# A change to a kernel

A Trainium2 kernel in raw Bass. Each change is traced through the code before it is run; then its result is given, and at the end why.

## The inputs

From the reference program:

~~~python
kernel_name = 'mk_decoder_preln_d2_seqx_r8_7d42bb'
~~~

The reference program's inputs, by name, type and shape:

~~~text
x: float32 [2, 512, 128]
ctx_1024: float32 [2, 77, 128]
L0_attn_Wq: float32 [128, 128]
L0_attn_bq: float32 [128]
L0_attn_Wk: float32 [128, 128]
L0_attn_bk: float32 [128]
L0_attn_Wv: float32 [128, 128]
L0_attn_bv: float32 [128]
L0_attn_Wo: float32 [128, 128]
L0_attn_bo: float32 [128]
L0_attn_sample_idx: int32 [256]
L0_xattn_Wq: float32 [128, 128]
L0_xattn_bq: float32 [128]
L0_xattn_Wk: float32 [128, 128]
L0_xattn_bk: float32 [128]
L0_xattn_Wv: float32 [128, 128]
L0_xattn_bv: float32 [128]
L0_xattn_Wo: float32 [128, 128]
L0_xattn_bo: float32 [128]
L0_ffn_router_weight: float32 [16, 128]
L0_ffn_e_bias: float32 [16]
L0_ffn_gate_w: float32 [16, 64, 128]
L0_ffn_up_w: float32 [16, 64, 128]
L0_ffn_down_w: float32 [16, 128, 64]
L0_ffn_sh_gate_w: float32 [128, 128]
L0_ffn_sh_up_w: float32 [128, 128]
L0_ffn_sh_down_w: float32 [128, 128]
L1_attn_w_r: float32 [128, 128]
L1_attn_w_k: float32 [128, 128]
L1_attn_w_v: float32 [128, 128]
L1_attn_w_g: float32 [128, 128]
L1_attn_w_o: float32 [128, 128]
L1_attn_time_maa_k: float32 [128]
L1_attn_time_maa_v: float32 [128]
L1_attn_time_maa_r: float32 [128]
L1_attn_time_maa_g: float32 [128]
L1_attn_time_decay: float32 [16]
L1_attn_time_faaaa: float32 [16]
L1_attn_ln_g: float32 [128]
L1_attn_ln_b: float32 [128]
L1_xattn_W_q: float32 [128, 128]
L1_xattn_b_q: float32 [128]
L1_xattn_W_k: float32 [128, 128]
L1_xattn_b_k: float32 [128]
L1_xattn_W_v: float32 [128, 128]
L1_xattn_b_v: float32 [128]
L1_xattn_W_o: float32 [128, 128]
L1_xattn_b_o: float32 [128]
L1_ffn_router_w: float32 [4, 128]
L1_ffn_rn_g: float32 [128]
L1_ffn_rn_b: float32 [128]
L1_ffn_w1: float32 [4, 128, 256]
L1_ffn_ln_g: float32 [4, 256]
L1_ffn_ln_b: float32 [4, 256]
L1_ffn_w2: float32 [4, 256, 128]
L1_ffn_on_g: float32 [128]
L1_ffn_on_b: float32 [128]
~~~

## The kernel

This version passes the check below. Parts that the changes do not touch are left out, as marked.

~~~python
from contextlib import ExitStack
import concourse.bass as bass
from concourse import mybir
ALU = mybir.AluOpType
ACT = mybir.ActivationFunctionType
AXX = mybir.AxisListType.X
F32 = mybir.dt.float32
BF16 = mybir.dt.bfloat16
F32R = mybir.dt.float32r
I32 = mybir.dt.int32
U32 = mybir.dt.uint32
P = 128
D = 128
B, S = 2, 512
T = B * S
NT = T // P
CB = S // P
# ... lines 18 to 21 left out
G = H // 4
# ... lines 23 to 30 left out
NM = 9
# ... lines 32 to 35 left out
COLS = ["a_bq", "a_bk", "x0_bq", "x0_bk", "x1_bq", "x1_bk", "maa_k", "maa_v", "maa_r", "maa_g",
        "td", "rn_g", "rn_b", "hn_g", "hn_b"]
COL = {n: i for i, n in enumerate(COLS)}
NCOL = len(COLS) + 16
# ... lines 40 to 44 left out
def build(nc, x, sidx, consts, small, selx, bdx, cols, rows, wa, wb, ctxt, wm, rw, wr, tdrow, urow, w1, w2, rwf, ebias, out):
    with ExitStack() as ctx:
        def sb(name, shape, dt=F32):
            return ctx.enter_context(nc.sbuf_tensor(name, shape, dt))
        made = {}
        def s(name):
            if name not in made:
                made[name] = ctx.enter_context(nc.semaphore(name))
            return made[name]
        ps = ctx.enter_context(nc.psum_tensor("ps", [P, 8, 512], F32))
# ... lines 55 to 66 left out
        colsb = sb("colsb", [P, NCOL])
# ... lines 68 to 70 left out
        wm_sb = sb("wm_sb", [P, 3 * NM * P])
# ... lines 72 to 81 left out
        def col(n):
            return colsb[:, COL[n]:COL[n] + 1]
        def row(n):
            return rowsb[:, ROW[n] * P:(ROW[n] + 1) * P]
        def w(n):
            for names, t in ((WA, wa_sb), (WB, wb_sb), (WR, wr_sb)):
                if n in names:
                    i = names.index(n)
                    return t[:, i * P:(i + 1) * P]
        x_tm = sb("x_tm", [P, NT, D])
        xn_tm = sb("xn_tm", [P, NT, D])
        xnT = sb("xnT", [P, B, S + 1])
        KT = sb("KT", [P, B, S])
        V_tm = sb("V_tm", [P, NT, D])
        attnT = sb("attnT", [P, B, S])
# ... lines 97 to 108 left out
        Qh_f, Qh = sb2("Qh", [P, B, S])
        Ql_f, Ql = sb2("Ql", [P, B, S])
        Qp_f, Qp = sb2("Qp", [P, G, T])
# ... lines 112 to 122 left out
        mneg = sb("mneg", [P, B, S], F32R)
# ... lines 124 to 133 left out
        def xnchunk(c):
            return xnT[:, c // CB, 1 + (c % CB) * P:1 + (c % CB + 1) * P]
# ... lines 136 to 172 left out
        QTx = Qh_f
        NPT = 12
        PTx = [aux[:, i * S:(i + 1) * S] for i in range(8)] + [big[:, 4096 + i * S:4096 + (i + 1) * S] for i in range(4)]
        rsx = big[:, 6144:6656]
        NAT_BANK = ((0, 2, 6, 0, 2, 6, 0, 2), (6, 4, 6, 4, 6, 4, 6, 4))
# ... lines 178 to 186 left out
        rank = sb("rank", [P, NT, E])
        den = sb("den", [P, NT])
        comb = bd_f[:, 2560:3584].rearrange("p (c q n) -> p c q n", c=NT, q=4)
        combT = aux[:, 3072:4096].rearrange("p (b n) -> p b n", b=B)
        pairsel = sb("pairsel", [P, 2 * P])
        hs = [Qp_f[:, i // 2, (i % 2) * S:(i % 2 + 1) * S] for i in range(8)] + [bd_f[:, 0:S]] + \
# ... lines 193 to 200 stand in the diff
        Rw = aux[:, 0:1024].rearrange("p (b n) -> p b n", b=B)
        Ktm = aux[:, 1024:2048].rearrange("p (c n) -> p c n", c=NT)
        GT = aux[:, 2048:3072].rearrange("p (b n) -> p b n", b=B)
        Vx = big[:, 0:4096].rearrange("p (i h n) -> p i h n", i=2, h=H)
        gv = sb("gv", [P, B, CB * H])
        gn = sb("gn", [P, B, CB * H])
# ... lines 207 to 213 left out
        hn = [t.rearrange("p (c n) -> p c n", n=FE * FH) for t in
              (big[:, 0:4096], Wtab[:, :, :].rearrange("p h n -> p (h n)"),
               Qp_f[:, :, :].rearrange("p g t -> p (g t)")[:, 0:2 * FE * FH])]
# ... lines 217 to 232 left out
        def _(sp):
# ... lines 234 to 240 left out
            sp.dma_start(colsb[:, :], cols).then_inc(s("in_attn"), 16)
# ... lines 242 to 251 left out
            sp.dma_start(wr_sb[:, :], wr).then_inc(s("in_last"), 16)
            sp.dma_start(rw_sb[:, E:E + FE], rwf).then_inc(s("in_last"), 16)
            sp.wait_ge(s("x_up"), NT)
            sp.dma_start(sel_sb, selx).then_inc(s("in_sel"), 16)
            for b in range(B):
                sp.wait_ge(s(f"dn_ps{b}"), NM)
# ... lines 258 to 263 left out
        def wait_x(eng, k, c):
            if k == 0:
                eng.wait_ge(s(f"x_in{c // CB}"), 16)
            else:
                eng.wait_ge(s("x_up"), NT * (k - 1) + c + 1)
        @block.tensor
        def _(pe):
            mm, tr = nc.tensor.matmul, nc.tensor.transpose
            def keep_warm(n, bank):
                for _ in range(n):
                    mm(ps[:, bank, :], const16[:, 0:P], const16[:, 0:512], start=True, stop=True)
            def turn_batch(k, b, bank):
                for j in range(CB):
                    pe.wait_ge(s("xn"), NT * k + CB * b + j + 1)
                    i = tr(ps[:, bank, j * P:(j + 1) * P], xn_tm[:, CB * b + j, :], ident)
                i.then_inc(s("xnT_ps"), 1)
            def ln_transpose(k, sem="xn", out_sem="xnT_ps", bank=6):
                for b in range(B):
                    for j in range(CB):
                        pe.wait_ge(s(sem), NT * k + CB * b + j + 1)
                        i = tr(ps[:, bank + b, j * P:(j + 1) * P], xn_tm[:, CB * b + j, :], ident)
                    i.then_inc(s(out_sem), 1)
            pe.wait_ge(s("filled"), 1)
            keep_warm(24, 0)
            pe.wait_ge(s("in_first"), 16 * 3)
            ln_transpose(0)
# ... lines 290 to 298 left out
            for b in range(B):
                pe.wait_ge(s("xnT"), b + 1)
                mm(ps[:, 4 + b, :], w("a_q"), xnT[:, b, 1:S + 1], start=True, stop=True).then_inc(s("a_q_ps"), 1)
            for b in range(B):
                mm(ps[:, b, :], w("a_k"), xnT[:, b, 1:S + 1], start=True, stop=True).then_inc(s("a_k_ps"), 1)
# ... lines 304 to 308 left out
            def pre_groups():
                for i, (l, kind) in enumerate(PRE_ORDER):
# ... lines 311 to 393 left out
            for b in range(B):
                for c in range(CB):
                    mm(ps[:, 2, b * P:(b + 1) * P], inv_s, V_tm[:, CB * b + c, :], start=(c == 0), stop=(c == CB - 1))
                for c in range(CB):
                    i = mm(ps[:, 2, 256 + b:257 + b], V_tm[:, CB * b + c, :], inv_s[:, 0:1], start=(c == 0),
# ... lines 399 to 411 left out
            for n in range(NG + 3):
# ... lines 413 to 427 left out
                if 0 <= m < NG:
# ... lines 429 to 431 left out
                    for c in range(CB):
                        i = mm(ps[:, 4 + m % 2, 0:32], PTa[:, m % 2, c * P:(c + 1) * P],
                               V_tm[:, CB * b + c, 32 * g:32 * g + 32], start=(c == 0), stop=(c == CB - 1))
# ... lines 435 to 448 left out
            def context(l, k):
                L = f"x{l}"
                keep_warm(8, 2)
                ln_transpose(k)
                keep_warm(3, 2)
                for b in range(B):
                    pe.wait_ge(s("xnT"), 2 * k + b + 1)
                    mm(ps[:, 4 + b, :], w(f"{L}_q"), xnT[:, b, 1:S + 1], start=True, stop=True).then_inc(s("x_q_ps"), 1)
# ... lines 457 to 459 left out
                def natural(b, r):
                    j, u = r // 2, r % 2
                    bank, done = NAT_BANK[b][r], 16 * l + 8 * b
# ... lines 463 to 473 left out
                    for v in range(2):
                        rows = slice(32 * (2 * u + v), 32 * (2 * u + v) + 32)
                        mm(ps[:, bank + v, 0:4 * NC], QTx[rows, b, j * P:(j + 1) * P], Kbd[rows, l, b, 0:4 * NC],
# ... lines 477 to 534 left out
                    if c < 2:
                        values(0, c + 1)
                values(1, 0)
                values(1, 1)
                output_half(0, 0)
                output_half(0, 1)
# ... lines 541 to 546 stand in the diff
                b, i = n // NM, n % NM
                g, u = GU_BANK[moe_pair(n)]
                pe.wait_ge(s("xnT"), 2 * 2 + b + 1 if n < 5 else 2 * 2 + 2)
                if n >= 6:
                    pe.wait_ge(s("m_h1"), n - 2)
                elif n in (2, 3, 4):
                    pe.wait_ge(s("m_h1"), n - 1)
                mm(ps[:, g, :], wm_sb[:, i * P:(i + 1) * P], xnT[:, b, 1:S + 1], start=True,
                   stop=True).then_inc(s("g_ps"), 1)
                mm(ps[:, u, :], wm_sb[:, (NM + i) * P:(NM + i + 1) * P], xnT[:, b, 1:S + 1], start=True,
# ... lines 557 to 567 left out
            def down(b, i):
                n = NM * b + i
                if i < NM - 1:
                    pe.wait_ge(s("m_h2"), b * (NM - 1) + i + 1)
                else:
                    pe.wait_ge(s("m_h1"), NM * B)
                for c in range(CB):
                    r = mm(ps[:, 6 + b, c * P:(c + 1) * P], hs[n][:, c * P:(c + 1) * P],
                           wm_sb[:, (2 * NM + i) * P:(2 * NM + i + 1) * P], start=(i == NM - 1 and c == 0),
                           stop=(i == NM - 2), skip_group_check=True)
                r.then_inc(s(f"dn_ps{b}"), 1)
            keep_warm(6, 2)
            output_half(1, 0)
            turn_batch(2, 0, 3)
# ... lines 582 to 587 left out
            turn_batch(2, 1, 7)
            gate_up(4)
            pe.wait_ge(s("xnT"), 2 * 2 + 2)
# ... lines 591 to 601 left out
            for n in range(13, B * NM):
# ... lines 603 to 606 left out
            down(0, NM - 1)
            for i in range(3):
                down(0, i)
            for m in range(4, 8):
                expand(m)
            for i in range(3, 7):
                down(0, i)
            for m in range(8, 12):
                expand(m)
            down(0, 7)
            down(1, NM - 1)
            for i in range(3):
# ... lines 619 to 664 stand in the diff
                pe.wait_ge(s("r_kt"), b + 1)
                for q in range(4):
                    rows = slice(32 * q, 32 * q + 32)
                    if c >= 1:
                        pe.wait_ge(s("r_p"), 4 * (c - 1) + q + 1)
                    mm(ps[:, q, :], KTr[rows, b, ts], Rbd[rows, b, :, ts], start=True, stop=True).then_inc(s("r_s_ps"), 1)
            def r_state(c):
                if c % CB < CB - 1:
                    pe.wait_ge(s("r_kv"), 2 * (c // CB) + 2)
                    pe.wait_ge(s("r_vt"), c // CB + 1)
                    if c >= 1:
                        pe.wait_ge(s("um"), c - c // CB)
                    mm(ps[:, 5, 0:P], Ktm[:, c, :], V_tm[:, c, :], start=True, stop=True).then_inc(s("u_st_ps"), 1)
# ... lines 678 to 704 left out
                           ident, start=True, stop=True)
                i.then_inc(s("r_sp_ps"), 1)
            def r_output(b):
                pe.wait_ge(s("r_yg"), b + 1)
                pe.wait_ge(s("r_g"), B)
                pe.wait_ge(s("um"), B * (CB - 1))
# ... lines 711 to 723 stand in the diff
                    r_out(c - 1)
                if c == 1:
                    r_project_rows(1)
                if c in (2, 3):
                    r_project_g(c - 2)
                if c < NT:
# ... lines 730 to 741 left out
            def f_hidden(c):
                pe.wait_ge(s("xnT"), 2 * 5 + c // CB + 1)
# ... lines 744 to 775 left out
            keep_warm(6, 2)
            output_half(1, 0)
            turn_batch(5, 0, 3)
# ... lines 779 to 783 left out
            turn_batch(5, 1, 5)
            f_hidden(3)
            pe.wait_ge(s("rwgb"), 2)
            pe.wait_ge(s("xnT"), 2 * 5 + 2)
# ... lines 788 to 802 left out
        def _(act):
            A = nc.scalar.activation
            def copy_batch(k, b, bank):
                act.wait_ge(s("xnT_ps"), 2 * k + b + 1)
                A(xnT[:, b, 1:S + 1], ps[:, bank, :], ACT.Copy).then_inc(s("xnT"), 1)
            def ln_copy(k):
                for b in range(B):
                    if k == 0 and b == 0:
                        act.wait_ge(s("filled"), 2)
                    act.wait_ge(s("xnT_ps"), 2 * k + b + 1)
                    A(xnT[:, b, 1:S + 1], ps[:, 6 + b, :], ACT.Copy).then_inc(s("xnT"), 1)
            ln_copy(0)
            for b in range(B):
                act.wait_ge(s("xsamp_ps"), b + 1)
                A(xsamp[:, b, :], ps[:, b, 0:NS], ACT.Copy).then_inc(s("xsamp"), 1)
            act.wait_ge(s("in_attn"), 16 * 3)
            for b in range(B):
                act.wait_ge(s("ks_ps"), b + 1)
                A(KsT[:, b, :], ps[:, 2 + b, 0:NS], ACT.Identity, bias=col("a_bk")).then_inc(s("ks"), 1)
            for b in range(B):
                act.wait_ge(s("ks"), b + 1)
                A(Ksh[:, b, :], KsT[:, b, :], ACT.Copy).then_inc(s("ksh"), 1)
            for b in range(B):
                act.wait_ge(s("a_q_ps"), b + 1)
                A(QT[:, b, :], ps[:, 4 + b, :], ACT.Identity, bias=col("a_bq")).then_inc(s("a_q"), 1)
                act.wait_ge(s("a_q"), b + 1)
                A(Qh[:, b, :], QT[:, b, :], ACT.Copy).then_inc(s("a_qh"), 1)
            act.wait_ge(s("in_first"), 16 * 3)
            def key_blocks(m):
                act.wait_ge(s("a_kp_ps"), m + 1)
                for v in range(2):
# ... lines 834 to 836 left out
                    for j in range(4):
                        i = A(bda[:, u % 4, j, :], ps[:, 7, v * NS:(v + 1) * NS], ACT.Copy, scale=quad[:, j:j + 1])
                    i.then_inc(s("a_bd"), 1)
            def query_rows(m):
                act.wait_ge(s("a_pk_ps"), m + 1)
                A(Qp[:, m % G, (m // G) * S:(m // G + 1) * S], ps[:, 6, :], ACT.Copy).then_inc(s("a_qp"), 1)
            key_blocks(0)
            query_rows(0)
            for b in range(B):
                act.wait_ge(s("a_k_ps"), b + 1)
                A(KT[:, b, :], ps[:, b, :], ACT.Identity, bias=col("a_bk")).then_inc(s("a_k"), 1)
            def pre_copies():
                for i, (l, kind) in enumerate(PRE_ORDER):
                    act.wait_ge(s("pre_ps"), i + 1)
                    if kind == "k":
                        act.wait_ge(s("bkm"), 2)
                        src = ps[:, 6, 0:B * NCP].rearrange("p (b n) -> p b n", b=B)[:, :, 0:NC]
                        for j in range(4):
                            r = A(Kbd[:, l, :, j * NC:(j + 1) * NC], src, ACT.Identity, scale=gm[:, j:j + 1], bias=bkm[:, l, j:j + 1])
                    else:
                        r = A(Vst[0:CW, l, kind, :, :], ps[0:CW, 6, 0:3 * P].rearrange("p (c n) -> p c n", c=3), ACT.Copy)
# ... lines 858 to 860 left out
            for n in range(B * G * CB):
# ... lines 862 to 868 left out
                elif n in QROWS_AT:
                    b = QROWS_AT.index(n)
                    act.wait_ge(s("a_qt_ps"), b + 1)
                    A(Qh[:, b, :], ps[:, 6, :], ACT.Copy).then_inc(s("a_qth"), 1)
                if n == 5:
                    act.wait_ge(s("in_ctx"), 16 * 9)
                    A(lamr[:, :], tdr[:, :], ACT.Exp).then_inc(s("lam"), 1)
                    A(lamc[:, 0:1], col("td"), ACT.Exp).then_inc(s("lam"), 1)
                if n == 13:
                    act.wait_ge(s("lam_ok"), 4)
                    A(rpow[:, :], trow, ACT.Exp, scale=lamc[:, 1:2]).then_inc(s("tabs"), 1)
                    A(kpow[:, :], lamr[:, :], ACT.Exp, scale=ncol).then_inc(s("tabs"), 1)
                    A(w128, lamc[:, 1:2], ACT.Exp, scale=float(P)).then_inc(s("tabs"), 1)
                if n == 21:
                    act.wait_ge(s("gap"), 1)
# ... lines 884 to 889 stand in the diff
            for n in range(B * G + 1):
                if n < B * G:
                    act.wait_ge(s("nb"), n + 1)
                    if n >= 2:
                        act.wait_ge(s("pta_ps"), n - 1)
                    A(Pa[:, n % 2, :], ps[:, n % 2, :], ACT.Exp, bias=nb[:, n:n + 1], scale=ASCALE,
                      accum_out=rsum[:, n:n + 1]).then_inc(s("a_exp"), 1)
                m = n - 1
                if m >= 0:
# ... lines 899 to 901 left out
                    A(PTa[:, m % 2, :], ps[:, 2 + m % 2, :], ACT.Copy).then_inc(s("pta"), 1)
            for b in range(B):
                act.wait_ge(s("ao_ps"), b + 1)
                A(attnT[:, b, :], ps[:, 6 + b, :], ACT.Identity, bias=Vmc[:, b:b + 1]).then_inc(s("a_at"), 1)
            def context(l, k):
                L = f"x{l}"
                ln_copy(k)
                for b in range(B):
                    act.wait_ge(s("x_q_ps"), 2 * l + b + 1)
                    A(QTx[:, b, :], ps[:, 4 + b, :], ACT.Identity, bias=col(f"{L}_bq")).then_inc(s("x_qt"), 1)
                def negative_max(b):
                    act.wait_ge(s("x_mt_ps"), 2 * l + b + 1)
                    A(mneg[:, b, :], ps[:, MAX_BANK[b], :], ACT.Copy, scale=-1.0).then_inc(s("x_mneg"), 1)
                if l == 0:
                    act.wait_ge(s("in_sel"), 16)
                    for q in range(4):
                        i = A(pairsel[32 * q:32 * q + E, :].rearrange("p (v n) -> p v n", v=2),
                              sel_sb[0:E, :].rearrange("p (v q n) -> p v q n", v=2, q=4)[:, :, q, :], ACT.Copy)
                    i.then_inc(s("selx"), 1)
                negative_max(0)
                for n in range(24):
# ... lines 923 to 926 left out
                    A(PTx[n % NPT][0:CW, :], ps[0:CW, n % 4, :], ACT.Exp, scale=ASCALE).then_inc(s("x_exp"), 1)
# ... lines 928 to 934 left out
            copy_batch(2, 0, 3)
            for n in range(4):
                silu(n)
            copy_batch(2, 1, 7)
            silu(4)
            act.wait_ge(s("rl_ps"), 1)
            A(sg[:, :, :].rearrange("p c e -> p (c e)"), ps[:, 4, 0:NT * E], ACT.Exp, scale=-1.0).then_inc(s("m_en"), 1)
            for n in range(5, 13):
                silu(n)
            for b in range(B):
                act.wait_ge(s("cT_ps"), b + 1)
# ... lines 946 to 952 stand in the diff
                for j in range(4):
                    i = A(Rbd[:, b, j, ts], ps[:, 4, ts], ACT.Copy, scale=gm[:, j:j + 1])
                i.then_inc(s("rbd"), 1)
            def r_keys(b):
                act.wait_ge(s("r_pj_ps"), 4 * b + 2)
# ... lines 958 to 964 stand in the diff
                A(GT[:, b, :], ps[:, 4, :], ACT.Silu).then_inc(s("r_g"), 1)
            def r_sum(b):
                act.wait_ge(s("y_ps"), 4 * CB * (b + 1))
                A(yc[:, b, :], ps[:, 6 + b, :], ACT.Copy).then_inc(s("r_y"), 1)
            def r_deviation(b):
                act.wait_ge(s("r_var"), b + 1)
                A(gn[:, b, :], gv[:, b, :], ACT.Sqrt).then_inc(s("r_sd"), 1)
            act.wait_ge(s("in_last"), 16 * 2)
            A(rwgb[:, 0:FE], rw_sb[:, E:E + FE], ACT.Copy, scale=col("rn_g")).then_inc(s("rwgb"), 1)
            A(rwgb[:, FE:2 * FE], rw_sb[:, E:E + FE], ACT.Copy, scale=col("rn_b")).then_inc(s("rwgb"), 1)
            act.wait_ge(s("gm"), 1)
            r_blocks(0, 0)
# ... lines 977 to 982 stand in the diff
            r_values(1)
            r_gates(0)
            r_gates(1)
            r_sum(0)
            r_deviation(0)
# ... lines 988 to 990 left out
            copy_batch(5, 0, 3)
            copy_batch(5, 1, 5)
            def f_norm(c):
                act.wait_ge(s("f_st"), c + 1)
                for e in range(FE - 1):
                    if e == 2:
                        act.wait_ge(s("f_hv"), c + 1)
                    A(hn[c][:, e * FH:(e + 1) * FH], ps[:, HB[c % 3] + e // 2, (e % 2) * FH:(e % 2 + 1) * FH],
                      ACT.Identity, scale=frs[:, c, e:e + 1], bias=fnm[:, c, e:e + 1]).then_inc(s("f_hn"), 1)
            def f_relu(b, q):
# ... lines 1001 to 1003 left out
                A(hidT[:, q, :], ps[:, 4 + (8 * b + q) % 2, :], ACT.Relu, scale=colsb[:, len(COLS) + q:len(COLS) + q + 1],
                  bias=colsb[:, len(COLS) + 8 + q:len(COLS) + 9 + q]).then_inc(s("f_hT"), 1)
# ... lines 1006 to 1018 left out
        def _(dve):
# ... lines 1020 to 1025 left out
            def ln_stats(k, b):
                cs = range(CB * b, CB * b + CB)
                for c in cs:
                    wait_x(dve, k, c)
                    i = V.bn_stats(st[:, c, :], x_tm[:, c, :])
                link(i)
                for c in cs:
                    i = V.bn_aggr(mv[:, c, :], st[:, c, :])
                link(i)
                V.tensor_scalar(veps[:, CB * b:CB * b + CB], mv[:, CB * b:CB * b + CB, 1], 1e-5, None,
                                ALU.add).then_inc(s("veps"), 1)
            def ln_norm(k, b):
                dve.wait_ge(s("rstd"), 2 * k + b + 1)
                for c in range(CB * b, CB * b + CB):
                    V.tensor_scalar(xn_tm[:, c, :], x_tm[:, c, :], mv[:, c, 0:1], rstd[:, c:c + 1],
                                    ALU.subtract, ALU.mult).then_inc(s("xn"), 1)
            def add_residual(bank, b, sem, ops):
                dve.wait_ge(s(ops), b + 1)
                cs = slice(CB * b, CB * b + CB)
                V.tensor_tensor(x_tm[:, cs, :], ps[:, bank, :].rearrange("p (c d) -> p c d", c=CB), x_tm[:, cs, :],
                                ALU.add).then_inc(s(sem), CB)
            ln_stats(0, 0)
            dve.wait_ge(s("in_first"), 16 * 3)
            V.tensor_reduce(gm[:, :], hmask.rearrange("p (g j) -> p j g", g=G), AXX, ALU.add).then_inc(s("gm"), 1)
            dve.wait_ge(s("gm"), 1)
            V.tensor_copy(indT[:, 0:4 * NC].rearrange("p (j n) -> p j n", j=4),
                          gm[:, :].unsqueeze(2).broadcast_to([P, 4, NC])).then_inc(s("gm"), 1)
# ... lines 1053 to 1056 left out
            ln_stats(0, 1)
            ln_norm(0, 0)
            ln_norm(0, 1)
            for b in range(B):
                dve.wait_ge(s("ksh"), b + 1)
                V.tensor_tensor(Ksl[:, b, :], KsT[:, b, :], Ksh[:, b, :].bitcast(F32), ALU.subtract).then_inc(s("ksl"), 1)
            for b in range(B):
                dve.wait_ge(s("a_qh"), b + 1)
                V.tensor_tensor(Ql[:, b, :], QT[:, b, :], Qh[:, b, :].bitcast(F32), ALU.subtract).then_inc(s("a_ql"), 1)
            dve.wait_ge(s("in_attn"), 16 * 3)
            for l in range(2):
                V.tensor_scalar(bkm[:, l, :], gm[:, :], col(f"x{l}_bk"), None, ALU.mult).then_inc(s("bkm"), 1)
            for b in range(B):
                dve.wait_ge(s("a_v_ps"), b + 1)
                V.tensor_tensor(V_tm[:, CB * b:CB * b + CB, :], ps[:, 2 + b, :].rearrange("p (c d) -> p c d", c=CB),
                                row("a_bv").unsqueeze(1).broadcast_to([P, CB, D]), ALU.add).then_inc(s("a_v"), 1)
# ... lines 1073 to 1075 left out
            for n in range(B * G * CB):
# ... lines 1077 to 1083 left out
                if n - 2 in QROWS_AT:
                    q = QROWS_AT.index(n - 2)
                    dve.wait_ge(s("a_qth"), q + 1)
                    V.tensor_tensor(Ql[:, q, :], ps[:, 6, :], Qh[:, q, :].bitcast(F32), ALU.subtract).then_inc(s("a_qtl"), 1)
            dve.wait_ge(s("mx"), 4 * NT)
            dve.wait_ge(s("mean_ps"), 1)
            V.tensor_tensor(Mx[:, :, :, :], Mx[:, :, :, :],
                            ps[:, 7, 0:NT * H].rearrange("p (b c h) -> p c b h", b=B, c=CB), ALU.subtract).then_inc(s("m"), 1)
# ... lines 1092 to 1102 left out
            for b in range(B):
                V.tensor_tensor(diag[b].rearrange("p (h n) -> p h n", h=H), idxf[:, :].unsqueeze(1).broadcast_to([32, H, SLOTS]),
                                ident[0:32, H * b:H * (b + 1)].unsqueeze(2).broadcast_to([32, H, SLOTS]),
# ... lines 1106 to 1117 left out
            for b in range(B):
# ... lines 1119 to 1121 left out
                V.scalar_tensor_tensor(out=Qbd[:, b, :, :], in0=ps[:, 2 + b, :].rearrange("p (h n) -> p h n", h=H),
                                       scalar=col("a_bq"), in1=hmask.unsqueeze(2).broadcast_to([P, H, SLOTS]),
                                       op0=ALU.add, op1=ALU.mult).then_inc(s("qbd"), 1)
            for n in range(B * G + 2):
# ... lines 1126 to 1132 left out
                if m >= 0:
# ... lines 1134 to 1138 left out
                    link(V.scalar_tensor_tensor(out=dgt[:, m, :], in0=ps[:, 4 + m % 2, 0:32], scalar=rinv[:, m:m + 1],
                                                in1=Vmb[:, b, 32 * g:32 * g + 32], op0=ALU.mult, op1=ALU.subtract))
                    V.tensor_tensor(dg[:, m, :], dgt[:, m, :], slotmask, ALU.mult).then_inc(s("dg"), 1)
            for b in range(B):
                dve.wait_ge(s("xb"), b + 1)
                add_residual(b, b, "x_up", "a_op_ps")
                ln_stats(1, b)
            ln_norm(1, 0)
            ln_norm(1, 1)
            def context(l, xbk, after):
                def take_max(b, r):
                    j, u = r // 2, r % 2
                    bank = NAT_BANK[b][r]
                    dve.wait_ge(s("x_s_ps"), 2 * (16 * l + 8 * b + r + 1))
                    V.tensor_reduce(mxp[:, b, j, 64 * u:64 * u + 64:HD].rearrange("p (v h) -> p v h", v=2),
                                    ps[:, bank:bank + 2, 0:4 * NC].rearrange("p v (h n) -> p v h n", n=NC),
                                    AXX, ALU.max).then_inc(s("x_mx"), 1)
                def normalise(b, halves):
                    dve.wait_ge(s("x_sum"), 24 * l + 12 * b + 12)
                    for h in halves:
                        half_of = slice(h * 256, h * 256 + 256)
                        src, r = ps[:, SUM_BANK[b], half_of], rsx[:, half_of]
                        if l == 0:
                            link(V.tensor_scalar(r, src, 1e-9, None, ALU.add))
# ... lines 1163 to 1167 left out
                def add_output(b):
# ... lines 1169 to 1171 left out
                    V.tensor_tensor(x_tm[:, cs, :], ps[:, OUT_BANK[b], :].rearrange("p (c d) -> p c d", c=CB), x_tm[:, cs, :],
                                    ALU.add).then_inc(s("x_up"), CB)
# ... lines 1174 to 1179 left out
                ln_stats(after, 0)
                normalise(1, (0,))
                ln_norm(after, 0)
                normalise(1, (1,))
                return add_output
            def product(n):
                u = GU_BANK[n % 2 if n < 5 else (2, 1, 0)[(n - 5) % 3]][1]
                dve.wait_ge(s("m_silu"), n + 1)
                dve.wait_ge(s("u_ps"), n + 1)
                V.tensor_tensor(hs[n], hs[n], ps[:, u, :], ALU.mult).then_inc(s("m_h1"), 1)
            add_output = context(0, 2, 2)
            product(0)
            add_output(1)
            ln_stats(2, 1)
            product(1)
            ln_norm(2, 1)
            product(2)
            product(3)
            product(4)
            dve.wait_ge(s("m_en"), 1)
            dve.wait_ge(s("in_moe"), 16 * 3)
            link(V.tensor_scalar(sg[:, :, :], sg[:, :, :], 1.0, None, ALU.add))
            link(V.reciprocal(sg[:, :, :], sg[:, :, :]))
            link(V.tensor_tensor(sc[:, :, :], sg[:, :, :], eb_sb[:, :].unsqueeze(1).broadcast_to([P, NT, E]), ALU.add))
            product(5)
# ... lines 1205 to 1215 left out
            V.tensor_tensor(r4(7), r4(4), r4(5), ALU.add).then_inc(s("pair_sum"), 1)
            product(6)
            dve.wait_ge(s("pair_sum"), 1)
            def rank_of(vals, cnt, dst, before, t1, t2):
                me = vals.unsqueeze(3).broadcast_to([P, NT, cnt, cnt])
                other = vals.unsqueeze(2).broadcast_to([P, NT, cnt, cnt])
                bm = before.unsqueeze(1).broadcast_to([P, NT, cnt, cnt])
# ... lines 1223 to 1225 left out
                link(V.tensor_tensor(t1, t1, t2, ALU.add))
# ... lines 1227 to 1230 left out
            product(7)
            link(V.tensor_scalar(r4(1), r4(0), 1.5, None, ALU.is_lt))
            link(V.memset(masked[:, :, E:E + 4], NEG))
            link(V.tensor_tensor(masked[:, :, 0:E].rearrange("p c (g e) -> p c g e", g=EG), s4,
                                 r4(1).unsqueeze(3).broadcast_to([P, NT, EG, 4]), ALU.mult))
# ... lines 1236 to 1238 left out
            product(8)
# ... lines 1240 to 1243 left out
            product(9)
            link(V.tensor_scalar(rank[:, :, :], struck[:, :, 0:E], STRUCK, None, ALU.is_equal))
            link(V.tensor_tensor(rank[:, :, :], rank[:, :, :], sg[:, :, :], ALU.mult))
            link(V.reduce_sum(den[:, :], rank[:, :, :], AXX))
            link(V.tensor_scalar(den[:, :], den[:, :], 1e-20, None, ALU.add))
            link(V.reciprocal(den[:, :], den[:, :]))
            link(V.tensor_scalar(den[:, :], den[:, :], 2.5, None, ALU.mult))
# ... lines 1251 to 1295 stand in the diff
                                       op0=ALU.mult, op1=ALU.add).then_inc(s("r_yc"), 1)
                dve.wait_ge(s("r_yc"), b + 1)
                V.tensor_tensor(sq[:, b, :], yc[:, b, :], yc[:, b, :], ALU.mult).then_inc(s("r_sq"), 1)
            def r_variance(b):
                dve.wait_ge(s("r_var_ps"), b + 1)
                V.tensor_scalar(gv[:, b, :], ps[:, 6 + b, 0:CB * H], 1.0 / HD, 64e-5, ALU.mult, ALU.add).then_inc(s("r_var"), 1)
            def r_scale(b):
# ... lines 1303 to 1308 left out
                V.scalar_tensor_tensor(out=gx[b].rearrange("p (g d) -> p g d", d=HD), in0=t.unsqueeze(2).broadcast_to(wide),
                                       scalar=1.5, in1=r.unsqueeze(2).broadcast_to(wide), op0=ALU.add,
                                       op1=ALU.mult).then_inc(s("r_rs"), 1)
            def r_gate(b):
# ... lines 1313 to 1315 left out
                link(V.tensor_scalar(y, y, col("hn_g"), col("hn_b"), ALU.mult, ALU.add))
                V.tensor_tensor(y, y, GT[:, b, :], ALU.mult).then_inc(s("r_yg"), 1)
            for m in range(NT):
# ... lines 1319 to 1325 left out
                if j < CB - 1:
# ... lines 1327 to 1336 left out
                    else:
                        dve.wait_ge(s("state"), k)
                        V.scalar_tensor_tensor(out=St[:, k % 2, :], in0=St[:, (k - 1) % 2, :], scalar=w128, in1=Um[:, :],
                                               op0=ALU.mult, op1=ALU.add).then_inc(s("state"), 1)
# ... lines 1341 to 1353 left out
            def add_recurrence(b):
                dve.wait_ge(s("r_op_ps"), b + 1)
                cs = slice(CB * b, CB * b + CB)
                V.tensor_tensor(x_tm[:, cs, :], ps[:, 4 + b, :].rearrange("p (c d) -> p c d", c=CB), x_tm[:, cs, :],
                                ALU.add).then_inc(s("x_up"), CB)
            add_recurrence(0)
            ln_stats(4, 0)
            r_gate(1)
            ln_norm(4, 0)
            add_recurrence(1)
            ln_stats(4, 1)
            ln_norm(4, 1)
            add_output = context(1, 4, 5)
            add_output(1)
            ln_stats(5, 1)
            def f_stats(c):
# ... lines 1370 to 1376 left out
                V.tensor_scalar(fve[:, c, :], fmv[:, c, :, 1], 1e-5, None, ALU.add).then_inc(s("f_ve"), 1)
            def f_shift(c):
# ... lines 1379 to 1382 left out
                V.tensor_scalar(hn[c][:, e * FH:(e + 1) * FH], ps[:, HB[c % 3] + 1, FH:2 * FH], fmv[:, c, e, 0:1],
                                frs[:, c, e:e + 1], ALU.subtract, ALU.mult).then_inc(s("f_hv"), 1)
            def f_combine(c):
                dve.wait_ge(s("f_o_ps"), c + 1)
                bank = ps[:, 6 + c % 2, :]
                link(V.tensor_scalar(otm[:, c, :], bank[:, 0:P], fw[:, c, 0:1], None, ALU.mult))
                for e in range(1, FE):
                    i = V.scalar_tensor_tensor(out=otm[:, c, :], in0=bank[:, e * P:(e + 1) * P], scalar=fw[:, c, e:e + 1],
                                               in1=otm[:, c, :], op0=ALU.mult, op1=ALU.add)
# ... lines 1392 to 1395 left out
            ln_norm(5, 1)
# ... lines 1397 to 1400 left out
            V.tensor_scalar(f2[:, :], f2[:, :], 1e-5, None, ALU.add).then_inc(s("f_v2"), 1)
# ... lines 1402 to 1407 left out
            link(V.tensor_tensor(lg[:, :, :], raw, f2[:, :].unsqueeze(2).broadcast_to([P, NT, FE]), ALU.mult))
            link(V.tensor_tensor(lg[:, :, :], lg[:, :, :], ps[:, 4, NT * FE:(NT + 1) * FE].unsqueeze(1).broadcast_to([P, NT, FE]),
                                 ALU.add))
            link(V.tensor_reduce(f1[:, :], lg[:, :, :], AXX, ALU.max))
            V.tensor_tensor(fsm[:, :, :], lg[:, :, :], f1[:, :].unsqueeze(2).broadcast_to([P, NT, FE]),
                            ALU.subtract).then_inc(s("fsub"), 1)
# ... lines 1414 to 1419 left out
            link(V.tensor_tensor(fsm[:, :, :], fsm[:, :, :], f1[:, :].unsqueeze(2).broadcast_to([P, NT, FE]), ALU.mult))
# ... lines 1421 to 1426 left out
            link(V.tensor_scalar(f1[:, :], f1[:, :], 1e-8, None, ALU.add))
            f_shift(5)
            link(V.reciprocal(f1[:, :], f1[:, :]))
            link(V.tensor_tensor(fw[:, :, :], fw[:, :, :], f1[:, :].unsqueeze(2).broadcast_to([P, NT, FE]), ALU.mult))
# ... lines 1431 to 1434 left out
            def last_layernorm(b):
# ... lines 1436 to 1444 left out
                V.tensor_scalar(veps[:, sl], mv[:, sl, 1], 1e-5, None, ALU.add).then_inc(s("veps"), 1)
                dve.wait_ge(s("rstd"), 2 * 6 + b + 1)
                for c in cs:
                    i = V.tensor_scalar(otm[:, c, :], otm[:, c, :], mv[:, c, 0:1], rstd[:, c:c + 1], ALU.subtract, ALU.mult)
                link(i)
                link(V.tensor_tensor(otm[:, sl, :], otm[:, sl, :], row("on_g").unsqueeze(1).broadcast_to([P, CB, D]), ALU.mult))
                dve.wait_ge(s("xb"), 6 + b + 1)
                V.tensor_tensor(otm[:, sl, :], otm[:, sl, :], x_tm[:, sl, :], ALU.add).then_inc(s("final"), 1)
# ... lines 1453 to 1457 left out
        def _(pool):
            Gp = nc.gpsimd
            def inv_std(k):
                for b in range(B):
                    pool.wait_ge(s("veps"), 2 * k + b + 1)
                    sl = slice(CB * b, CB * b + CB)
                    Gp.tensor_tensor(rstd[:, sl], veps[:, sl], half[:, 0:CB], ALU.pow).then_inc(s("rstd"), 1)
            def with_bias(k, name):
                for b in range(B):
                    pool.wait_ge(s("xn"), NT * k + CB * (b + 1))
                    sl = slice(CB * b, CB * b + CB)
                    Gp.tensor_tensor(x_tm[:, sl, :], x_tm[:, sl, :], row(name).unsqueeze(1).broadcast_to([P, CB, D]),
                                     ALU.add).then_inc(s("xb"), 1)
            def repeat_context():
                for b in range(B):
                    Gp.tensor_copy(ctx4[:, b, 0:4 * NC].rearrange("p (h n) -> p h n", h=4),
                                   ctxT[:, b, 0:NC].unsqueeze(1).broadcast_to([P, 4, NC]))
                Gp.memset(ctx4[:, :, 4 * NC:KP], 0.0).then_inc(s("ctxrep"), 1)
            def prepare_blocks():
                Gp.memset(mxp[:, :, :, :], 0.0)
                Gp.memset(indT[:, 4 * NC:KP].bitcast(F32), 0.0)
                Gp.memset(Kbd[:, :, :, 4 * NC:KP], 0.0).then_inc(s("x_init"), 1)
            def value_blocks(l):
                for b in range(B):
                    pool.wait_ge(s("pre"), 3 * l + 2 + b)
                    v = Vst[0:CW, l, b, :, :]
                    Gp.tensor_tensor(v, v, row(f"x{l}_bv")[0:CW].unsqueeze(1).broadcast_to([CW, 3, P]), ALU.add).then_inc(s("vb"), 1)
                    pool.wait_ge(s("vb"), 2 * l + b + 1)
                    v = v.rearrange("p c (g n) -> p c g n", g=G)
                    Gp.tensor_tensor(v, v, headsum[0:CW, :, :].unsqueeze(2).broadcast_to([CW, 3, G, 32]), ALU.mult).then_inc(s("vbdx"), 1)
            Gp.memset(half[:, :], -0.5).then_inc(s("filled"), 1)
            Gp.memset(xnT[:, :, 0:1], 0.0).then_inc(s("filled"), 1)
            Gp.memset(sel4[:, :, :].bitcast(F32), 0.0).then_inc(s("filled"), 1)
# ... lines 1491 to 1494 left out
            for t, where in terms.items():
                i = Gp.tensor_copy(sel4[:, t, :].rearrange("p (h t d) -> p h t d", t=4, d=HD)[:, :, where, :],
                                   ident.rearrange("p (h d) -> p h d", d=HD).unsqueeze(2).broadcast_to([P, H, 2, HD]))
            i = Gp.tensor_copy(ones_r[:, :], ones[0:32, :])
# ... lines 1499 to 1504 left out
            Gp.tensor_scalar(lamr[:, :], lamr[:, :], 3.0e38, None, ALU.min).then_inc(s("lam_ok"), 1)
            Gp.tensor_scalar(lamc[:, 0:1], lamc[:, 0:1], 3.0e38, None, ALU.min).then_inc(s("lam_ok"), 1)
            pool.wait_ge(s("lam_ok"), 2)
            Gp.tensor_scalar(lamc[:, 1:2], lamc[:, 0:1], -1.0, None, ALU.mult).then_inc(s("lam_ok"), 2)
            Gp.tensor_tensor(Wtab[:, :, :], gapT.unsqueeze(1).broadcast_to([P, H, P]),
                             lamr[:, ::HD].unsqueeze(2).broadcast_to([P, H, P]), ALU.mult).then_inc(s("gap"), 1)
# ... lines 1511 to 1513 left out
            Gp.memset(Vx[:, :, :, :], 0.0).then_inc(s("filled"), 1)
            pool.wait_ge(s("wexp"), 1)
            Gp.tensor_tensor(Wtab[:, :, :], Wtab[:, :, :], causal.unsqueeze(1).broadcast_to([P, H, P]),
                             ALU.mult).then_inc(s("wmask"), 1)
            inv_std(1)
            pool.wait_ge(s("x_mx"), 2)
            with_bias(1, "x0_bo")
            Gp.memset(comb[:, :, :, E:32], 0.0).then_inc(s("filled"), 1)
# ... lines 1522 to 1533 stand in the diff
                    pool.wait_ge(s("y_ps"), 4 * (c - 1))
# ... lines 1535 to 1542 stand in the diff
            inv_std(5)
            for c in range(NT):
                if c == 1:
                    pool.wait_ge(s("f_v2"), 1)
                    Gp.tensor_tensor(f2[:, :], f2[:, :], half[:, 0:NT], ALU.pow).then_inc(s("f_r2"), 1)
                pool.wait_ge(s("f_ve"), c + 1)
                Gp.tensor_tensor(frs[:, c, :], fve[:, c, :], half[:, 0:FE], ALU.pow).then_inc(s("f_rs"), 1)
            with_bias(5, "on_b")
            inv_std(6)
def kernel(**inputs):
# ... lines 1553 to 1559 left out
    def every(v):
        return np.broadcast_to(v, (P,) + v.shape)
# ... lines 1562 to 1566 left out
    consts = side([np.eye(P, dtype=f), np.ones((P, P), f), np.full((P, P), 1.0 / S, f), gap, causal, same_head,
                   every(np.arange(S, dtype=f))])
# ... lines 1569 to 1594 left out
    wr = side([a[R1 + n].T for n in ("w_r", "w_k", "w_v", "w_g", "w_o")])
# ... lines 1596 to 1612 left out
    args.append(nc.dram_tensor("out_dram", (B, S, D), F32, kind="ExternalOutput").ap())
    build(nc, *args)
    return run_bass_kernel_spmd(nc, [arrays], core_ids=[0]).results[0]["out_dram"]
~~~

## The check

Each version is built for the chip and then run in the instruction-level simulator with its race detector on. The run must end, and the outputs must be finite and agree with the reference within bounds. A version can fail by a data race, a semaphore race, a deadlock, NaN or inf, wrong values, a read of memory that it has not written, or a refusal by the build. The simulator fills memory that was never written with NaN and refuses most reads of bytes that still belong to an earlier tile.

## Change 1, to the kernel above

~~~diff
--- before.py
+++ after.py
@@ -193,8 +193,8 @@
              [big[:, 4096 + i * S:4096 + (i + 1) * S] for i in range(8)] + [bd_f[:, 2048:2048 + S]]
         GU_BANK = ((0, 2), (1, 3), (6, 7))
         W_BANK = (1, 3, 0, 2)
-        xx = Qh_f[:, :, :]
-        mixes = Qp_f[:, :, :].rearrange("p m (b n) -> p m b n", b=B)
+        wmix = sb("wmix", [P, 4, 2, P])
+        mixc = sb("mixc", [P, 4])
         Rbd = bd_f[:, :].rearrange("p (b j t) -> p b j t", b=B, j=4)
         KTr = Ql_f
         Pr = big[:, 4096:8192].rearrange("p (i h t) -> p i h t", i=2, h=H)
@@ -541,6 +541,45 @@
                 values(1, 2)
                 return output_half
             output_half = context(0, 1)
+            def now(b, j=None):
+                return xnT[:, b, 1:S + 1] if j is None else xnT[:, b, 1 + j * P:1 + (j + 1) * P]
+            def before(b, j=None):
+                return xnT[:, b, 0:S] if j is None else xnT[:, b, j * P:(j + 1) * P]
+            def mixed(bank, b, i):
+                mm(ps[:, bank, :], wmix[:, i, 0, :], now(b), start=True, stop=False)
+                return mm(ps[:, bank, :], wmix[:, i, 1, :], before(b), start=False, stop=True)
+            def mixed_rows(bank, b, i):
+                for j in range(CB):
+                    o = ps[:, bank, j * P:(j + 1) * P]
+                    mm(o, now(b, j), wmix[:, i, 0, :], start=True, stop=False)
+                    r = mm(o, before(b, j), wmix[:, i, 1, :], start=False, stop=True)
+                return r
+            def r_project_r(b):
+                pe.wait_ge(s("xnT"), 2 * 3 + b + 1)
+                if b:
+                    pe.wait_ge(s("rbd"), 2)
+                    pe.wait_ge(s("r_kv"), 1)
+                mixed(4, b, 0).then_inc(s("r_pj_ps"), 1)
+            def r_project_k(b):
+                if b:
+                    pe.wait_ge(s("r_kv"), 2)
+                mixed((5, 7)[b], b, 1).then_inc(s("r_pj_ps"), 1)
+            def r_project_rows(b):
+                if b:
+                    pe.wait_ge(s("rbd"), 4)
+                    pe.wait_ge(s("r_kv"), 3)
+                mixed_rows((6, 4)[b], b, 1).then_inc(s("r_pj_ps"), 1)
+                if b:
+                    pe.wait_ge(s("r_kt"), 2)
+                else:
+                    pe.wait_ge(s("x_up"), 3 * NT)
+                mixed_rows(7, b, 2).then_inc(s("r_pj_ps"), 1)
+            def r_project_g(b):
+                if b:
+                    pe.wait_ge(s("r_g"), 1)
+                else:
+                    pe.wait_ge(s("r_kv"), 4)
+                mixed(4, b, 3).then_inc(s("r_gp_ps"), 1)
             def moe_pair(n):
                 return n % 2 if n < 5 else (2, 1, 0)[(n - 5) % 3]
             def gate_up(n):
@@ -619,46 +658,16 @@
                 down(1, i)
             for m in range(12, 16):
                 expand(m)
-            for i in range(3, 8):
-                down(1, i)
-            keep_warm(8, 4)
-            pe.wait_ge(s("x_up"), 3 * NT)
-            ln_transpose(3)
-            keep_warm(3, 4)
-            pe.wait_ge(s("in_last"), 16 * 2)
-            def r_project_r(b):
-                pe.wait_ge(s("mix"), 4 * b + 2)
-                if b:
-                    pe.wait_ge(s("rbd"), 2)
-                    pe.wait_ge(s("r_kv"), 1)
-                mm(ps[:, 4, :], w("w_r"), mixes[:, 2, b, :], start=True, stop=True).then_inc(s("r_pj_ps"), 1)
-            def r_project_k(b):
-                pe.wait_ge(s("mix"), 4 * b + 3)
-                if b:
-                    pe.wait_ge(s("r_kv"), 2)
-                mm(ps[:, (5, 7)[b], :], w("w_k"), mixes[:, 0, b, :], start=True, stop=True).then_inc(s("r_pj_ps"), 1)
-            def r_project_rows(b):
-                if b:
-                    pe.wait_ge(s("rbd"), 4)
-                    pe.wait_ge(s("r_kv"), 3)
-                else:
-                    pe.wait_ge(s("xnT"), 8)
-                for j in range(CB):
-                    i = mm(ps[:, (7, 4)[b], j * P:(j + 1) * P], mixes[:, 0, b, j * P:(j + 1) * P], w("w_k"), start=True, stop=True)
-                i.then_inc(s("r_pj_ps"), 1)
-                pe.wait_ge(s("mix"), 4 * b + 4)
-                if b:
-                    pe.wait_ge(s("r_kt"), 2)
-                for j in range(CB):
-                    i = mm(ps[:, (6, 7)[b], j * P:(j + 1) * P], mixes[:, 1, b, j * P:(j + 1) * P], w("w_v"), start=True, stop=True)
-                i.then_inc(s("r_pj_ps"), 1)
-            def r_project_g(b):
-                pe.wait_ge(s("mix_g"), b + 1)
-                if b:
-                    pe.wait_ge(s("r_g"), 1)
-                else:
-                    pe.wait_ge(s("r_kv"), 4)
-                mm(ps[:, 4, :], w("w_g"), mixes[:, 3, b, :], start=True, stop=True).then_inc(s("r_gp_ps"), 1)
+            turn_batch(3, 0, 6)
+            down(1, 3)
+            down(1, 4)
+            pe.wait_ge(s("wmix"), 8)
+            r_project_r(0)
+            down(1, 5)
+            r_project_k(0)
+            down(1, 6)
+            down(1, 7)
+            r_project_rows(0)
             def r_scores(c):
                 b, ts = c // CB, slice((c % CB) * P, (c % CB + 1) * P)
                 pe.wait_ge(s("rbd"), 2 * b + (c % CB) // 2 + 1)
@@ -711,13 +720,12 @@
                 for c in range(CB * b, CB * b + CB):
                     i = mm(ps[:, 4 + b, (c % CB) * P:(c % CB + 1) * P], xchunk(c, yc), w("w_o"), start=True, stop=True)
                 i.then_inc(s("r_op_ps"), 1)
-            r_project_r(0)
-            r_project_k(0)
-            r_project_rows(0)
             for c in range(NT + 1):
                 if c < NT:
                     r_scores(c)
                 if c == 0:
+                    pe.wait_ge(s("r_vt"), 1)
+                    turn_batch(3, 1, 7)
                     r_project_r(1)
                     r_project_k(1)
                 if c >= 1:
@@ -884,6 +892,13 @@
                     A(Wtab[:, :, :], Wtab[:, :, :], ACT.Exp, scale=-1.0).then_inc(s("wexp"), 1)
             act.wait_ge(s("mT_ps"), 1)
             A(MT[:, 0, :], ps[0:32, 6, :], ACT.Copy).then_inc(s("mT"), 1)
+            act.wait_ge(s("in_last"), 16 * 2)
+            A(mixc[:, :], colsb[:, COL["maa_k"]:COL["maa_k"] + 4], ACT.Copy, scale=-1.0, bias=1.0).then_inc(s("mixc"), 1)
+            act.wait_ge(s("mixc"), 1)
+            for i, (wn, mn) in enumerate((("w_r", "maa_r"), ("w_k", "maa_k"), ("w_v", "maa_v"), ("w_g", "maa_g"))):
+                o = COL[mn] - COL["maa_k"]
+                A(wmix[:, i, 0, :], w(wn), ACT.Copy, scale=mixc[:, o:o + 1]).then_inc(s("wmix"), 1)
+                A(wmix[:, i, 1, :], w(wn), ACT.Copy, scale=col(mn)).then_inc(s("wmix"), 1)
             act.wait_ge(s("vm_ps"), B)
             A(Vmb[:, :, :].rearrange("p b d -> p (b d)"), ps[:, 2, 0:2 * P], ACT.Copy).then_inc(s("vm"), 1)
             A(Vmc[:, :], ps[:, 2, 256:256 + B], ACT.Copy).then_inc(s("vm"), 1)
@@ -946,7 +961,7 @@
                 A(combT[:, b, :], ps[:, 5 - b, :], ACT.Copy).then_inc(s("combT"), 1)
             for n in range(13, B * NM):
                 silu(n)
-            ln_copy(3)
+            copy_batch(3, 0, 6)
             def r_blocks(b, h):
                 ts = slice(h * 256, (h + 1) * 256)
                 act.wait_ge(s("r_pj_ps"), 4 * b + 1)
@@ -958,7 +973,7 @@
                 A(KTr[:, b, :], ps[:, (5, 7)[b], :], ACT.Copy).then_inc(s("r_kt"), 1)
             def r_values(b):
                 act.wait_ge(s("r_pj_ps"), 4 * b + 4)
-                A(V_tm[:, CB * b:CB * b + CB, :], ps[:, (6, 7)[b], :].rearrange("p (c d) -> p c d", c=CB),
+                A(V_tm[:, CB * b:CB * b + CB, :], ps[:, 7, :].rearrange("p (c d) -> p c d", c=CB),
                   ACT.Copy).then_inc(s("r_vt"), 1)
             def r_gates(b):
                 act.wait_ge(s("r_gp_ps"), b + 1)
@@ -977,6 +992,7 @@
             r_keys(0)
             r_blocks(0, 1)
             r_values(0)
+            copy_batch(3, 1, 7)
             r_blocks(1, 0)
             r_keys(1)
             r_blocks(1, 1)
@@ -1251,45 +1267,48 @@
             dve.wait_ge(s("filled"), 5)
             V.tensor_tensor(comb[:, :, :, 0:E], rank[:, :, :].unsqueeze(2).broadcast_to([P, NT, 4, E]),
                             den[:, :].unsqueeze(2).unsqueeze(3).broadcast_to([P, NT, 4, E]), ALU.mult).then_inc(s("comb"), 1)
-            for n in range(10, B * NM):
-                product(n)
             dve.wait_ge(s("wmask"), 1)
             dve.wait_ge(s("in_ctx"), 16 * 9)
             def add_bonus(h):
                 V.scalar_tensor_tensor(out=Wtab[:, h, :], in0=ident, scalar=ur[:, h:h + 1], in1=Wtab[:, h, :],
                                        op0=ALU.mult, op1=ALU.add)
-            for m in range(B * (NM - 1)):
+            def weigh(m):
                 n = m // (NM - 1) * NM + m % (NM - 1)
                 dve.wait_ge(s("m_h1"), n + 1)
                 dve.wait_ge(s("w_ps"), m + 1)
                 V.tensor_tensor(hs[n], hs[n], ps[:, W_BANK[m % 4], :], ALU.mult).then_inc(s("m_h2"), 1)
-                add_bonus(m)
-            for b in range(B):
+            def add_moe(b):
                 dve.wait_ge(s(f"dn_ps{b}"), NM)
                 cs = slice(CB * b, CB * b + CB)
                 V.tensor_tensor(x_tm[:, cs, :], ps[:, 6 + b, :].rearrange("p (c d) -> p c d", c=CB), x_tm[:, cs, :],
                                 ALU.add).then_inc(s("x_up"), CB)
-                ln_stats(3, b)
+            for n in range(10, B * NM):
+                product(n)
+                add_bonus(2 * (n - 10))
+                add_bonus(2 * (n - 10) + 1)
+            for m in range(10):
+                weigh(m)
+            add_moe(0)
+            ln_stats(3, 0)
+            weigh(10)
+            weigh(11)
             ln_norm(3, 0)
-            ln_norm(3, 1)
-            for b in range(B):
-                dve.wait_ge(s("xnT"), 2 * 3 + b + 1)
-                V.tensor_tensor(xx[:, b, :], xnT[:, b, 0:S], xnT[:, b, 1:S + 1], ALU.subtract).then_inc(s("mix"), 1)
-                dve.wait_ge(s("mix"), 4 * b + 1)
-                for i, n in ((2, "maa_r"), (0, "maa_k"), (1, "maa_v")):
-                    V.scalar_tensor_tensor(out=mixes[:, i, b, :], in0=xx[:, b, :], scalar=col(n), in1=xnT[:, b, 1:S + 1],
-                                           op0=ALU.mult, op1=ALU.add).then_inc(s("mix"), 1)
+            for m in range(12, 16):
+                weigh(m)
+            add_moe(1)
+            ln_stats(3, 1)
             def r_decay_queries(b):
                 dve.wait_ge(s("rbd"), 2 * b + 2)
                 V.tensor_tensor(Rw[:, b, :].rearrange("p (c t) -> p c t", c=CB), ps[:, 4, :].rearrange("p (c t) -> p c t", c=CB),
                                 rpow[:, :].unsqueeze(1).broadcast_to([P, CB, P]), ALU.mult).then_inc(s("r_kv"), 1)
             def r_decay_keys(b):
                 dve.wait_ge(s("r_pj_ps"), 4 * b + 3)
-                V.tensor_tensor(Ktm[:, CB * b:CB * b + CB, :], ps[:, (7, 4)[b], :].rearrange("p (c d) -> p c d", c=CB),
+                V.tensor_tensor(Ktm[:, CB * b:CB * b + CB, :], ps[:, (6, 4)[b], :].rearrange("p (c d) -> p c d", c=CB),
                                 kpow[:, :].unsqueeze(1).broadcast_to([P, CB, D]), ALU.mult).then_inc(s("r_kv"), 1)
             dve.wait_ge(s("tabs"), 3)
             r_decay_queries(0)
             r_decay_keys(0)
+            ln_norm(3, 1)
             def r_centre(b):
                 dve.wait_ge(s("r_mean_ps"), b + 1)
                 V.scalar_tensor_tensor(out=yc[:, b, :], in0=ps[:, 6 + b, :], scalar=-1.0 / HD, in1=yc[:, b, :],
@@ -1522,12 +1541,6 @@
             inv_std(2)
             inv_std(3)
             pool.wait_ge(s("filled"), 5)
-            def mix_gate(b):
-                pool.wait_ge(s("mix"), 4 * (b + 1))
-                pool.wait_ge(s("r_kv"), 2)
-                Gp.tensor_tensor(mixes[:, 3, b, :], xx[:, b, :], col("maa_g").broadcast_to([P, S]), ALU.mult).then_inc(s("mix_gx"), 1)
-                pool.wait_ge(s("mix_gx"), b + 1)
-                Gp.tensor_tensor(mixes[:, 3, b, :], mixes[:, 3, b, :], xnT[:, b, 1:S + 1], ALU.add).then_inc(s("mix_g"), 1)
             for c in range(NT):
                 pool.wait_ge(s("r_vt"), c // CB + 1)
                 if c >= 2:
@@ -1535,8 +1548,6 @@
                 o = 2048 * (c % 2)
                 Gp.tensor_copy(big[:, o:o + H * (P + HD)].rearrange("p (h n) -> p h n", h=H)[:, :, 0:HD],
                                V_tm[:, c, :].rearrange("p (h d) -> p h d", h=H)).then_inc(s("vx"), 1)
-                if c in (1, 2):
-                    mix_gate(c - 1)
             inv_std(4)
             pool.wait_ge(s("x_mx"), 16 + 2)
             with_bias(4, "x1_bo")
~~~

### Trace

1. Hunks in order.
 - Aliases: `xx` (Qh_f) and `mixes` (Qp_f) go. `wmix` [P,4,2,P] fp32 (4096 bytes per partition) and `mixc` [P,4] (16 bytes) come.
 - PE helpers: `mixed`, `mixed_rows`, and new projection functions on banks 4, 5/7, 6/4 and 7.
 - PE MoE tail: `turn_batch(3,0,6)`, the last downs and the batch-0 projections are interleaved. `keep_warm`, `ln_transpose(3)` and waits on `in_last` and `mix` leave.
 - PE recurrence loop: at c=0, wait `r_vt`, then `turn_batch(3,1,7)`.
 - ACT: fold block after `mT`; `copy_batch(3,0,6)` and `copy_batch(3,1,7)`; `r_values` always reads bank 7.
 - DVE: bonuses move beside products; `weigh` and `add_moe` are interleaved; mixes go; `r_decay_keys` reads bank (6,4)[b]; `ln_norm(3,1)` moves after it.
 - Pool: `mix_gate` goes.

2. Algebra. The old operand was x + (prev − x)·maa. maa belongs to the contraction partition, so scaling weight rows by (1−maa) for `now` and maa for `before` is equal. `mixc` reads four columns from `COL["maa_k"]`=6, ordered k, v, r, g; o is 2 for r, 0 for k, 1 for v, 3 for g. In `mixed_rows` the activations are lhsT and wmix is rhs, giving token-major rows as before. Column 0 of xnT is zeroed by `Gp.memset(xnT[:, :, 0:1], 0.0)`.

3. Are the fold operands written and legal? ACT waits `in_last` 32 for wr_sb and earlier `in_attn` 48 for colsb. `mixc` is produced and waited on before use. The Trainium skill's ScalarE page gives func(scale·in+bias), with scale and bias immediates or [128,1] pointers, so both Copy forms fit. PE waits `wmix` 8, exactly four pairs. That wait also covers the removed PE `in_last` wait: ACT had received 32 before making wmix. The printed SP line for wr precedes its `x_up` wait, so no printed cycle arises; lines 242 to 251 are left out.

4. PSUM accumulation. `mixed` uses start=True/stop=False, then start=False/stop=True on the same columns. For j=0, 1, 3 in `mixed_rows`, each pair finishes before the next start. That start clears only bits in the bank, as the Trainium skill's PSUM page states, and finished columns keep their data. Open `down(1,*)` sums sit in bank 7, while the inserted transposes and projections use 6, 4 and 5. Hence no start clears the bits of an unfinished down group.

5. Does the DVE/PE interleave deadlock?
 - DVE runs weigh 0..9; `add_moe(0)` needs `dn_ps0` 9. PE issues down(0,8), then 0..7, the last needing m_h2 8. This precedes all batch-1 downs.
 - down(1,2) needs m_h2 11, met by weigh(10), whose expand is already issued.
 - The waits inside `expand` are left out. Four rotating banks imply that expand(15) needs weigh(11), which comes before `ln_norm(3,0)`.
 - `turn_batch(3,0,6)` needs xn 25..28. `ln_norm(3,0)` needs rstd 7, from Pool after veps 7.
 - weigh 12..15 need w_ps 13..16, all issued before that turn. down(1,3) needs m_h2 12 and down(1,7) needs 16.
 No cycle is found here.

6. Bank 6: moe sum, transpose, K rows, y. The transposes follow xn 25, after the `add_moe(0)` read (ln_stats waits x_up up to 20). ACT copies after xnT_ps 7 and raises xnT to 7; `r_project_r(0)` waits 7, before `mixed_rows(6,...)`. DVE reads at `r_pj_ps` 3. Could r_out(0) overwrite bank 6 early, since K has replaced V there? At c=0, `r_project_k(1)` waits `r_kv` 2; r_out(0) is issued at c=1. That line orders it.

7. Bank 7: down(1) sum, V, transpose, K(1), V(1). V(0) waits x_up 24, after add_moe(1)'s read. The transpose waits `r_vt` 1. ACT copies it and raises xnT to 8; `r_project_r(1)` waits 2·3+1+1=8 before `r_project_k(1)` writes bank 7. V(1) waits `r_kt` 2. Each previous reader is waited for.

8. Banks 4, 5 and 0..3. The combT copies read 5 then 4; later expands consume combT before the projections. R(1) waits rbd 2 and r_kv 1. K rows(1) in 4 waits rbd 4 and r_kv 3; g waits r_kv 4, then r_g 1. Scores on 0..3 follow the x_up 24 wait, after every weigh. `r_pj_ps` runs 1..4 then 5..8, matching ACT's 4b+1, 4b+2, 4b+4 and DVE's 4b+3.

9. Second-half cycle? PE: r_scores(0), `r_vt` 1, turn_batch(3,1,7) needing xn 29..32. DVE supplies these after r_decay_keys(0), needing only rbd 2 and r_pj_ps 3. ACT: r_values(0) at r_pj_ps 4, then copy_batch at xnT_ps 8. `ln_stats(3,1)` precedes, so Pool's rstd 8 arrives. PE has issued everything these need, so the chain advances.

10. Earlier writes into shared buffers. Rbd batch 0 is bd_f[0:2048], overlapping hs[8]. ACT waits r_pj_ps 1; down(0,8) is earlier on PE, whose matmuls complete in program order per the tensor-engine page. Batch 1 covers hs[17] at 2048, read by down(1,8), and comb; both reads are earlier. Pr (big 4096..8191) overlaps hs[9..16], but waits on scores issued after down(1,7). Rw and Ktm take aux 0..2047, while combT sits at 3072..4095. xnT batch 0 is overwritten only after xnT_ps 7, behind all gate/up matmuls; `r_project_g` later reads unchanged layer-3 data.

11. Bonuses: n=10..17 covers h=0..15 once. The `wmask` and `in_ctx` waits stay ahead. Pool raises `wmask` before its `inv_std(1)` and the later MoE chain, so waiting earlier closes no loop. The finished Wtab is first read by the recurrence, after many semaphored DVE operations following bonus 15.

12. Removed waits. `mix` and `mix_g` guarded deleted buffers; xnT 7/8 now guards the operands. Pool keeps `r_vt` and `y_ps`. The increment `r_kv` is unchanged, four in all. The two new SBUF tensors hold 4112 bytes; the total cannot be formed from the printed allocations. Semaphores drop by one on balance.

13. Weighing: the riskiest access is K rows in bank 6 before y overwrites it, closed by `pe.wait_ge(s("r_kv"), 2)` in `r_project_k(1)`. Remaining exposure is hidden lines and SBUF room. No printed fault stands; the forecast is a pass.

Verdict before the run: it passes the check (chance of passing: 85 in 100).

### Result

The version passed the check.

## Why change 1 passed

A near version deadlocked:

~~~text
DeadlockException: Deadlock detected!
simulate(): machine quiescent with 62 timeline(s) still parked — deadlock:
  core 0 I-1100: parked on SemWait { wait: SyncWait { sync_type: semaphore, id: 107, ant_name: Some("x_up"), wait_mode: sem_ge_imm, wait_value: Some(32), wait_reg: None }, receive_overhead_ns: 29 }
  core 0 I-2276: parked on SemWait { wait: SyncWait { sync_type: semaphore, id: 191, ant_name: Some("r_pj_ps"), wait_mode: sem_ge_imm, wait_value: Some(4), wait_reg: None }, receive_overhead_ns: 8 }
[cut]
~~~

From that version to this one:

~~~diff
--- before.py
+++ after.py
@@ -573,5 +573,5 @@
                     pe.wait_ge(s("r_kt"), 2)
                 else:
-                    pe.wait_ge(s("x_up"), 4 * NT)
+                    pe.wait_ge(s("x_up"), 3 * NT)
                 mixed_rows(7, b, 2).then_inc(s("r_pj_ps"), 1)
             def r_project_g(b):
~~~

The easiest place to break is bank 7. It holds the batch-1 MoE sum until `add_moe(1)` reads it, then takes V of batch 0 through `mixed_rows(7, b, 2)`. `pe.wait_ge(s("x_up"), 3 * NT)` orders the two.

With NT = 8 the limit is 24. By the printed lines `x_up` reaches 8 after attention, 16 after the `add_output(1)` that follows `context(0, 2, 2)` (the call for batch 0 is among the lines left out), 20 after `add_moe(0)` and 24 after `add_moe(1)`. That last add needs `dn_ps1` at 9. PE has already issued `down(1, 7)` by then, so the wait can be met, and it comes after the last read of bank 7.

The near version waited for 4 * NT = 32. Only `add_recurrence` lifts `x_up` from 24 to 32, and it waits on `r_op_ps`, which PE raises in `r_output`. PE would have to pass `r_project_rows(0)` first, so it waits on its own later work.

The message shows both ends: I-1100 is parked on `x_up` at 32, likely this PE wait. I-2276 is parked on `r_pj_ps` at 4, likely `r_values(0)`, since the V projection is the fourth increment. The rule comes from the code: a wait may ask only for increments that do not depend on instructions behind it on the same queue. No run shows a smaller limit (not run).

On a chip. No chip run of this version is shown, and a pass in the simulator leaves that open.

The trace in hindsight. The forecast was right. Step 7 carries it: V of batch 0 waits for `x_up` 24, after the `add_moe(1)` read. Step 5 supplies the downs behind that count, but no step adds up who raises `x_up` to 24 or sets it against 32.

Step 9 is false in "needing only rbd 2 and r_pj_ps 3": `dve.wait_ge(s("tabs"), 3)` stands before `r_decay_queries(0)` too. ACT raises `tabs` three times at n == 13 of its earlier loop, so the chain still advances.

Step 4 lists j=0, 1, 3, but with CB = 4 `mixed_rows` also runs j=2; its argument holds for that pair as well. Step 5 inferred the waits in `expand` from four rotating banks; those lines are left out. Step 12 could form no space total. The pass settles for the simulator that the kernel fits, finishes and shows no race there.

To carry over. When projections move ahead of a later phase, recount each moved cumulative wait: where it is the wait that guards a reused PSUM bank, its limit must include the last reader of that bank, and in every case no increment that depends on work queued behind the wait on the same engine.
